# A change to a kernel

A Trainium2 kernel in Tile. Each change is traced through the code before it is run; then its result is given, and at the end why.

## The inputs

The reference program's inputs, by name, type and shape:

~~~text
L0_attn_a_x: float32 [4, 1024, 256]
L0_attn_a_kernel: float32 [3, 16, 256, 64]
L0_attn_a_WO: float32 [1, 1024, 256]
L0_attn_b_w_down_q: float32 [128, 256]
L0_attn_b_w_down_kv: float32 [128, 256]
L0_attn_b_w_up_q: float32 [1024, 128]
L0_attn_b_w_up_k: float32 [1024, 128]
L0_attn_b_w_up_v: float32 [1024, 128]
L0_attn_b_w_out: float32 [256, 1024]
L0_attn_b_ln_scale: float32 [256]
L0_attn_b_ln_bias: float32 [256]
L0_ffn_w1: float32 [256, 1024]
L0_ffn_b1: float32 [1024]
L0_ffn_w2: float32 [1024, 256]
L0_ffn_b2: float32 [256]
~~~

## The kernel

This version passes the check below.

~~~python
from contextlib import ExitStack
import concourse.bass as bass
import concourse.tile as tile
from concourse import mybir
from concourse.bass import ts
from concourse.masks import make_identity
from concourse._compat import with_exitstack
F32 = mybir.dt.float32
AF = mybir.ActivationFunctionType
ALU = mybir.AluOpType
AX = mybir.AxisListType
PSUM = bass.MemoryType.PSUM
P = 128
B, S, D = 4, 1024, 256
H, DH = 16, 64
F = 1024
NC = D // P
NT = S // P
NF = F // P
QB = 512
NQB = S // QB
TQ = QB // P
SQ = 32
NG = P // SQ
HB = 2
NHB = NT // HB
LAG = 4
EPS = 1e-5
@with_exitstack
def hybrid_block_kernel(
    ctx: ExitStack,
    tc: tile.TileContext,
    x, wqkv_a, wo_a, wdq, wdkv, wuq, wuk, wuv, wo_b, ln_s, ln_b, w1, b1, w2, b2,
    rope_cos, rope_sin, out,
):
    nc = tc.nc
    ctx.enter_context(tc.manual_schedule())
    const = ctx.enter_context(tc.tile_pool(name="const", bufs=1))
    small = ctx.enter_context(tc.tile_pool(name="small", bufs=6))
    ps_sc = ctx.enter_context(tc.tile_pool(name="ps_sc", bufs=3, space=PSUM))
    ps_av = ctx.enter_context(tc.tile_pool(name="ps_av", bufs=1, space=PSUM))
    ps_mm = ctx.enter_context(tc.tile_pool(name="ps_mm", bufs=1, space=PSUM))
    xv = x.rearrange("(b t p) d -> b p t d", p=P, t=NT)
    ov = out.rearrange("(b t p) d -> b p t d", p=P, t=NT)
    xs = [const.tile([P, NT, D], F32, tag=f"x{b}", name=f"x{b}") for b in range(B)]
    for h in range(NQB):
        nc.sync.dma_start(xs[0][:, ts(h, TQ), :], xv[0, :, ts(h, TQ), :])
    ident = const.tile([P, P], F32, name="ident")
    make_identity(nc, ident)
    eps = const.tile([P, 1], F32, name="eps")
    nc.vector.memset(eps, EPS)
    b1_sb = const.tile([P, NF], F32, name="b1_sb")
    lns_sb = const.tile([P, NC], F32, name="lns_sb")
    lnb_sb = const.tile([P, NC], F32, name="lnb_sb")
    def load_rest():
        for b in range(1, B):
            nc.sync.dma_start(xs[b], xv[b])
        nc.gpsimd.dma_start(b1_sb, b1.rearrange("(c p) -> p c", p=P))
        nc.gpsimd.dma_start(lns_sb, ln_s.rearrange("(c p) -> p c", p=P))
        nc.gpsimd.dma_start(lnb_sb, ln_b.rearrange("(c p) -> p c", p=P))
    def row_stats(src, n):
        stats = small.tile([P, n, 6], F32, tag="stats", name="stats")
        mv = small.tile([P, n, 2], F32, tag="mv", name="mv")
        for t in range(n):
            nc.vector.bn_stats(stats[:, t, :], src[:, t, :])
            nc.vector.bn_aggr(mv[:, t, :], stats[:, t, :])
        return mv
    def inverse_std(mv, n):
        rstd = small.tile([P, n], F32, tag="rstd", name="rstd")
        nc.scalar.activation(rstd, mv[:, :, 1], AF.Sqrt, bias=eps)
        nc.vector.reciprocal(rstd, rstd)
        return rstd
    def normalize(dst, src, mv, rstd, n):
        for t in range(n):
            nc.vector.tensor_scalar(
                dst[:, t, :], src[:, t, :], mv[:, t, 0:1], rstd[:, t : t + 1],
                op0=ALU.subtract, op1=ALU.mult,
            )
    def transposed(dst, src, c, affine=None):
        tr = ps_mm.tile([P, TQ, P], F32, tag="mm", name="tr")
        for t in range(TQ):
            nc.tensor.transpose(tr[:, t, :], src[:, t, ts(c, P)], ident)
        trf = tr.rearrange("p t q -> p (t q)")
        if affine is None:
            nc.scalar.copy(dst[:, c, :], trf)
        else:
            nc.scalar.activation(
                dst[:, c, :], trf, AF.Identity,
                scale=affine[0][:, c : c + 1], bias=affine[1][:, c : c + 1],
            )
    def paired(out, parts):
        for i, (lhsT, rhs) in enumerate(parts):
            for j in range(2):
                nc.tensor.matmul(
                    out[ts(j, DH)], lhsT[:, ts(j, DH)], rhs,
                    start=(i == 0), stop=(i == len(parts) - 1),
                )
    def attention(prep_batch, prep_pair, wo_sb, stack):
        pool = lambda name, bufs: stack.enter_context(tc.tile_pool(name=name, bufs=bufs))
        pp, tp, ptp, otp, tmp = pool("p", 2), pool("T", 2), pool("pT", 2), pool("oT", 2), pool("tmp", 1)
        wp = pool("wide", 1)
        pairs = [(b, pr) for b in range(B) for pr in range(NF)]
        steps = [(g, qs) for g in range(len(pairs)) for qs in range(NT)]
        n = len(steps)
        before, after = {}, {}
        tiles = {}
        for g, (b, pr) in enumerate(pairs):
            if pr == 0:
                for k, f in prep_batch(b):
                    before.setdefault(NT * g - 3 * NT + k if g else -2, []).append(f)
            got, work = prep_pair(b, pr)
            tiles[g] = got
            for k, f in work:
                before.setdefault(NT * g - NT + k if g else -2, []).append(f)
        sc, probs, total, wide, T, pT, av, oT = {}, {}, {}, {}, {}, {}, {}, {}
        def scores(s):
            g, qs = steps[s]
            qT, kT = tiles[g]["qT"], tiles[g]["kT"]
            for j in range(2):
                sc[s, j] = ps_sc.tile([P, S], F32, tag="sc", name="sc")
            for m in range(S // 512):
                for j in range(2):
                    rows = slice(j * DH, (j + 1) * DH)
                    nc.tensor.matmul(
                        sc[s, j][:, ts(m, 512)], qT()[rows, ts(qs, P)], kT()[rows, ts(m, 512)],
                        start=True, stop=True,
                    )
        def exponentials(s):
            h, q = divmod(s, HB)
            if q == 0:
                total[h] = small.tile([P, HB, 2], F32, tag="total", name="total")
            p = probs[s] = pp.tile([P, 2, S], F32, tag="p", name="p")
            for j in range(2):
                nmax = small.tile([P, 1], F32, tag="nmax", name="nmax")
                nc.vector.tensor_reduce(nmax, sc[s, j], AX.X, ALU.max, negate=True)
                nc.scalar.activation(
                    p[:, j, :], sc.pop((s, j)), AF.Exp, bias=nmax,
                    accum_out=total[h][:, q, j : j + 1],
                )
        def turn(s):
            h, q = divmod(s, HB)
            if q == 0:
                T[h] = tp.tile([P, NG, HB, 2 * NT, SQ], F32, tag="T", name="T")
            nc.vector.transpose(
                T[h][:, :, q, :, :].rearrange("p c k i -> p k c i"),
                probs.pop(s).rearrange("p j (k c i) -> p (j k) c i", c=NG, i=SQ),
            )
            if q == HB - 1:
                pT[h] = ptp.tile([P, NG, HB, 2 * NT, SQ], F32, tag="pT", name="pT")
                for a in range(NG):
                    for c in range(NG):
                        nc.sync.dma_start(pT[h][ts(c, SQ), a], T[h][ts(a, SQ), c])
                T.pop(h)
                nc.vector.reciprocal(total[h], total[h])
        def weigh(h, part):
            g = HB * h // NT
            v = tiles[g]["v"]()
            if part == 0:
                t = total.pop(h)
                wide[h] = wp.tile([P, HB, 2, DH], F32, tag="wide", name="wide")
                nc.gpsimd.tensor_copy(wide[h], t.unsqueeze(3).to_broadcast([P, HB, 2, DH]))
                av[h] = ps_av.tile([P, 2, HB * P], F32, tag="av", name="av")
            for k in range(part * NT // 2, (part + 1) * NT // 2):
                for j in range(2):
                    nc.tensor.matmul(
                        av[h][ts(j, DH), 0, :], v[:, k, ts(j, DH)], pT[h][:, :, :, j * NT + k, :],
                        start=(k == 0), stop=(k == NT - 1),
                    )
            if part == 1:
                for q in range(HB):
                    paired(av[h][:, 1, ts(q, P)], [(wide[h][:, q].rearrange("p j d -> p (j d)"), ident)])
                wide.pop(h)
                both = tmp.tile([P, 2, HB * P], F32, tag="both", name="both")
                nc.scalar.copy(both, av.pop(h))
                oT[h] = otp.tile([P, HB * P], F32, tag="oT", name="oT")
                nc.gpsimd.tensor_tensor(
                    oT[h].rearrange("p (q a i) -> p a q i", a=NG, i=SQ),
                    both[:, 0].rearrange("p (a q i) -> p a q i", a=NG, i=SQ),
                    both[:, 1].rearrange("p (q a i) -> p a q i", a=NG, i=SQ),
                    op=ALU.mult,
                )
                pT.pop(h)
        def project(h):
            g, t0 = divmod(HB * h, NT)
            b, pr = pairs[g]
            po = ps_mm.tile([P, HB, D], F32, tag="mm", name="po")
            for t in range(HB):
                paired(po[:, t, :], [(oT[h][:, ts(t, P)], wo_sb[:, pr, :])])
            oT.pop(h)
            got = tmp.tile([P, HB, D], F32, tag="tmp", name="got")
            nc.scalar.copy(got, po)
            xd = xs[b][:, t0 : t0 + HB, :]
            nc.gpsimd.tensor_add(xd, xd, got)
        for s in range(-2, n + LAG + 3):
            for f in before.get(s, ()):
                f()
            if 0 <= s + 1 < n:
                scores(s + 1)
            if 0 <= s + 1 < n:
                exponentials(s + 1)
            if 0 <= s < n:
                turn(s)
            h, part = divmod(s - LAG, HB)
            if 0 <= h < n // HB:
                weigh(h, part)
            if part == 0 and 0 <= h - 1 < n // HB:
                project(h - 1)
    def ffn(store):
        with tc.tile_pool(name="fw", bufs=1) as fw, tc.tile_pool(name="fx", bufs=2) as fx, \
                tc.tile_pool(name="fh", bufs=2) as fh, tc.tile_pool(name="fg", bufs=2) as fg:
            w1_sb = fw.tile([P, NC, F], F32, name="w1_sb")
            w2_sb = fw.tile([P, NF, D], F32, name="w2_sb")
            b2_sb = fw.tile([P, D], F32, name="b2_sb")
            nc.gpsimd.dma_start(b2_sb, b2.partition_broadcast(P))
            nc.gpsimd.dma_start(w1_sb, w1.rearrange("(c p) f -> p c f", p=P))
            nc.gpsimd.dma_start(w2_sb, w2.rearrange("(c p) d -> p c d", p=P))
            def normed(b, qb):
                xb = xs[b][:, ts(qb, TQ), :]
                mv = row_stats(xb, TQ)
                rstd = inverse_std(mv, TQ)
                xn = fx.tile([P, TQ, D], F32, tag="xn", name="xn")
                normalize(xn, xb, mv, rstd, TQ)
                for t in range(TQ):
                    nc.gpsimd.tensor_add(xb[:, t, :], xb[:, t, :], b2_sb)
                hT = fh.tile([P, NC, QB], F32, tag="hT", name="hT")
                for c in range(NC):
                    transposed(hT, xn, c)
                return hT
            blocks = [(b, qb) for b in range(B) for qb in range(NQB)]
            hT = normed(*blocks[0])
            for n, (b, qb) in enumerate(blocks):
                gT = fg.tile([P, NF, QB], F32, tag="gT", name="gT")
                for f in range(NF):
                    ph = ps_sc.tile([P, QB], F32, tag="sc", name="ph")
                    for c in range(NC):
                        nc.tensor.matmul(
                            ph, w1_sb[:, c, ts(f, P)], hT[:, c, :],
                            start=(c == 0), stop=(c == NC - 1),
                        )
                    nc.scalar.activation(gT[:, f, :], ph, AF.Gelu, bias=b1_sb[:, f : f + 1])
                if n + 1 < len(blocks):
                    hT = normed(*blocks[n + 1])
                for t2 in range(TQ // 2):
                    po = ps_av.tile([P, 2, D], F32, tag="av", name="po")
                    for t in range(2):
                        for f in range(NF):
                            nc.tensor.matmul(
                                po[:, t, :], gT[:, f, ts(2 * t2 + t, P)], w2_sb[:, f, :],
                                start=(f == 0), stop=(f == NF - 1),
                            )
                    t0 = qb * TQ + 2 * t2
                    xd = xs[b][:, t0 : t0 + 2, :]
                    nc.vector.tensor_add(xd, xd, po)
                if store:
                    nc.sync.dma_start(ov[b, :, ts(qb, TQ), :], xs[b][:, ts(qb, TQ), :])
    with ExitStack() as st:
        pool = lambda name, bufs: st.enter_context(tc.tile_pool(name=name, bufs=bufs))
        wa, hp, xp, qkp, vp = pool("wa", 1), pool("ha", 2), pool("xa", 1), pool("qk", 2), pool("v", 2)
        wqkv_sb = wa.tile([P, 3, NC, F], F32, name="wqkv_sb")
        wo_sb = wa.tile([P, NF, D], F32, name="wo_sb")
        for i in (1, 0, 2):
            nc.gpsimd.dma_start(wqkv_sb[:, i], wqkv_a[i].rearrange("(c p) f -> p c f", p=P))
        nc.gpsimd.dma_start(wo_sb, wo_a.rearrange("(c p) d -> p c d", p=P))
        load_rest()
        scale_a = 1.0 / (DH * DH * H)
        hTs = {}
        def batch_a(b):
            work = []
            for qb in range(NQB):
                xb = xs[b][:, ts(qb, TQ), :]
                k = {}
                def first(xb=xb, k=k):
                    k["mv"] = row_stats(xb, TQ)
                def second(k=k):
                    k["rstd"] = inverse_std(k["mv"], TQ)
                def third(xb=xb, k=k):
                    k["xn"] = xp.tile([P, TQ, D], F32, tag="xn", name="xn")
                    normalize(k["xn"], xb, k["mv"], k["rstd"], TQ)
                def turned(c, k=k, qb=qb):
                    if c == 0:
                        hTs[b, qb] = hp.tile([P, NC, QB], F32, tag=f"hT{qb}", name=f"hT{qb}")
                    transposed(hTs[b, qb], k["xn"], c)
                work += [(8 * qb, first), (8 * qb + 1, second), (8 * qb + 2, third)]
                work += [(8 * qb + 4 + c, lambda c=c, f=turned: f(c)) for c in range(NC)]
            return work
        def pair_a(b, pr):
            made = {}
            def qk(i, qb):
                name = ("qT", "kT")[i]
                if qb == 0:
                    made[name] = qkp.tile([P, S], F32, tag=name, name=name)
                pq = ps_mm.tile([P, QB], F32, tag="mm", name="pq")
                paired(pq, [(wqkv_sb[:, i, c, ts(pr, P)], hTs[b, qb][:, c, :]) for c in range(NC)])
                dst = made[name][:, ts(qb, QB)]
                if i == 0:
                    nc.scalar.mul(dst, pq, scale_a)
                else:
                    nc.scalar.copy(dst, pq)
            def values(qb):
                if qb == 0:
                    made["v"] = vp.tile([P, NT, P], F32, tag="v", name="v")
                pv = ps_mm.tile([P, TQ, P], F32, tag="mm", name="pv")
                for t in range(TQ):
                    paired(pv[:, t, :], [
                        (hTs[b, qb][:, c, ts(t, P)], wqkv_sb[:, 2, c, ts(pr, P)]) for c in range(NC)
                    ])
                nc.scalar.copy(made["v"][:, ts(qb, TQ), :], pv)
            work = [(2 * (1 - i) + qb, lambda i=i, qb=qb: qk(i, qb)) for i in (1, 0) for qb in range(NQB)]
            work += [(4 + qb, lambda qb=qb: values(qb)) for qb in range(NQB)]
            return {name: lambda name=name: made[name] for name in ("qT", "kT", "v")}, work
        attention(batch_a, pair_a, wo_sb, st)
    ffn(store=False)
    with ExitStack() as st:
        pool = lambda name, bufs: st.enter_context(tc.tile_pool(name=name, bufs=bufs))
        wb, hp, xp, rp = pool("wb", 1), pool("hb", 2), pool("xb", 1), pool("rope", 2)
        cp, qkp, vp = pool("cb", 1), pool("qk", 2), pool("v", 2)
        wd_sb = wb.tile([P, 2, NC, P], F32, name="wd_sb")
        wu_sb = wb.tile([P, 3, F], F32, name="wu_sb")
        wsw_sb = wb.tile([P, 2, F], F32, name="wsw_sb")
        wo_sb = wb.tile([P, NF, D], F32, name="wo_sb")
        cos_sb = wb.tile([P, S], F32, name="cos_sb")
        sin_sb = wb.tile([P, S], F32, name="sin_sb")
        for i, w in enumerate((wdq, wdkv)):
            nc.sync.dma_start(wd_sb[:, i], w.rearrange("(c p) r -> p c r", p=P))
        for i, w in enumerate((wuq, wuk, wuv)):
            nc.sync.dma_start(wu_sb[:, i, :], w)
        for j in range(2):
            nc.sync.dma_start(cos_sb[j * DH : (j + 1) * DH, :], rope_cos)
            nc.sync.dma_start(sin_sb[j * DH : (j + 1) * DH, :], rope_sin)
        nc.sync.dma_start(wo_sb, wo_b.rearrange("(c p) d -> p c d", p=P))
        for i in range(2):
            src = wu_sb[:, i, :].rearrange("p (n two) -> p n two", two=2)
            dst = wsw_sb[:, i, :].rearrange("p (n two) -> p n two", two=2)
            nc.gpsimd.tensor_copy(dst[:, :, 0], src[:, :, 1])
            nc.gpsimd.tensor_copy(dst[:, :, 1], src[:, :, 0])
        scale_b = 1.0 / 8.0
        cs = {}
        def batch_b(b):
            work = []
            for qb in range(NQB):
                xb = xs[b][:, ts(qb, TQ), :]
                k = {}
                def first(xb=xb, k=k):
                    mv = row_stats(xb, TQ)
                    k["mv"], k["rstd"] = mv, inverse_std(mv, TQ)
                def second(xb=xb, k=k):
                    x1 = k["x1"] = xp.tile([P, TQ, D], F32, tag="x1", name="x1")
                    normalize(x1, xb, k["mv"], k["rstd"], TQ)
                    nc.gpsimd.tensor_add(xb, xb, x1)
                def third(k=k):
                    mv = row_stats(k["x1"], TQ)
                    k["mv"], k["rstd"] = mv, inverse_std(mv, TQ)
                def fourth(k=k):
                    normalize(k["x1"], k["x1"], k["mv"], k["rstd"], TQ)
                def turned(c, k=k):
                    if c == 0:
                        k["hT"] = hp.tile([P, NC, QB], F32, tag="hT", name="hT")
                    transposed(k["hT"], k["x1"], c, affine=(lns_sb, lnb_sb))
                def down(i, k=k, qb=qb):
                    if qb == 0:
                        cs[b, i] = cp.tile([P, S], F32, tag=f"c{i}", name=f"c{i}")
                    pc = ps_mm.tile([P, QB], F32, tag="mm", name="pc")
                    paired(pc, [(wd_sb[:, i, c, :], k["hT"][:, c, :]) for c in range(NC)])
                    nc.scalar.copy(cs[b, i][:, ts(qb, QB)], pc)
                work += [(8 * qb + m, f) for m, f in enumerate((first, second, third, fourth))]
                work += [(8 * qb + 4 + c, lambda c=c, f=turned: f(c)) for c in range(NC)]
                work += [(2 * NT + 1 - i, lambda i=i, f=down: f(i)) for i in range(2)]
            return work
        def pair_b(b, pr):
            made = {}
            def qk(i, m):
                name = ("qT", "kT")[i]
                if m == 0:
                    made[name] = qkp.tile([P, S], F32, tag=name, name=name)
                cols = ts(m, QB // 2)
                pq = ps_mm.tile([P, 2, QB // 2], F32, tag="mm", name="pq")
                for r, w in enumerate((wu_sb, wsw_sb)):
                    paired(pq[:, r, :], [(w[:, i, ts(pr, P)], cs[b, i][:, cols])])
                dst = made[name][:, cols]
                t2 = rp.tile([P, 2, QB // 2], F32, tag="t2", name="t2")
                nc.scalar.mul(t2, pq, (scale_b, 1.0)[i])
                nc.gpsimd.tensor_mul(dst, t2[:, 0, :], cos_sb[:, cols])
                nc.gpsimd.tensor_mul(t2[:, 1, :], t2[:, 1, :], sin_sb[:, cols])
                nc.gpsimd.tensor_add(dst, dst, t2[:, 1, :])
            def values(qb):
                if qb == 0:
                    made["v"] = vp.tile([P, NT, P], F32, tag="v", name="v")
                pv = ps_mm.tile([P, TQ, P], F32, tag="mm", name="pv")
                for t in range(TQ):
                    paired(pv[:, t, :], [(cs[b, 1][:, ts(qb * TQ + t, P)], wu_sb[:, 2, ts(pr, P)])])
                nc.scalar.copy(made["v"][:, ts(qb, TQ), :], pv)
            work = [(m + 4 * (1 - i), lambda i=i, m=m: qk(i, m)) for i in (1, 0) for m in range(2 * NQB)]
            work += [(4 + 2 * qb, lambda qb=qb: values(qb)) for qb in range(NQB)]
            return {name: lambda name=name: made[name] for name in ("qT", "kT", "v")}, work
        attention(batch_b, pair_b, wo_sb, st)
    ffn(store=True)
def _rope_tables():
    import numpy as np
    base = 10000.0
    inv_freq = 1.0 / base ** (np.arange(0, DH, 2, dtype=np.float32) / DH)
    freqs = np.outer(np.arange(S, dtype=np.float32), inv_freq)
    cos = np.concatenate([np.cos(freqs), np.cos(freqs)], -1)[:, ::2]
    sin = np.concatenate([np.sin(freqs), np.sin(freqs)], -1)[:, ::2]
    cos = np.repeat(cos.T, 2, axis=0)
    sin = np.repeat(sin.T, 2, axis=0)
    sin[0::2] *= -1.0
    return cos.astype(np.float32), sin.astype(np.float32)
def kernel(**inputs):
    import numpy as np
    import concourse.bacc as bacc
    from concourse.bass_utils import run_bass_kernel_spmd
    given = {k: np.asarray(v) for k, v in inputs.items()}
    a, b, f = "L0_attn_a_", "L0_attn_b_", "L0_ffn_"
    cos, sin = _rope_tables()
    laid = {
        "x": given[a + "x"].reshape(B * S, D),
        "wqkv_a": given[a + "kernel"].transpose(0, 2, 1, 3).reshape(3, D, F),
        "wo_a": given[a + "WO"][0].reshape(DH, H, D).transpose(1, 0, 2).reshape(F, D),
        "wdq": given[b + "w_down_q"].T,
        "wdkv": given[b + "w_down_kv"].T,
        "wuq": given[b + "w_up_q"].T,
        "wuk": given[b + "w_up_k"].T,
        "wuv": given[b + "w_up_v"].T,
        "wo_b": given[b + "w_out"].T,
        "ln_s": given[b + "ln_scale"],
        "ln_b": given[b + "ln_bias"],
        "w1": given[f + "w1"],
        "b1": given[f + "b1"],
        "w2": given[f + "w2"],
        "b2": given[f + "b2"],
        "rope_cos": cos,
        "rope_sin": sin,
    }
    nc = bacc.Bacc("TRN2", target_bir_lowering=False, num_devices=1)
    arrays, args = {}, []
    for name, v in laid.items():
        arrays[f"in_{name}"] = v = np.ascontiguousarray(v)
        args.append(
            nc.dram_tensor(f"in_{name}", v.shape, mybir.dt.from_np(v.dtype), kind="ExternalInput").ap()
        )
    args.append(nc.dram_tensor("out_0", (B * S, D), F32, kind="ExternalOutput").ap())
    with tile.TileContext(nc) as tc:
        hybrid_block_kernel(tc, *args)
    r = run_bass_kernel_spmd(nc, [arrays], core_ids=[0])
    return r.results[0]["out_0"].reshape(B, S, D)
~~~

## The check

Each version is built for the chip and then run in the instruction-level simulator with its race detector on. The run must end, and the outputs must be finite and agree with the reference within bounds. A version can fail by a data race, a semaphore race, a deadlock, NaN or inf, wrong values, a read of memory that it has not written, or a refusal by the build. The simulator fills memory that was never written with NaN and refuses most reads of bytes that still belong to an earlier tile. Tile gives a tile its slot at its first write; tiles of one tag take their slots in the order in which the code first writes them, while other ready work may be reordered; a deadlock over slots is found when the kernel is built.

## Change 1, to the kernel above

~~~diff
--- before.py
+++ after.py
@@ -24,7 +24,7 @@
 NG = P // SQ
 HB = 2
 NHB = NT // HB
-LAG = 4
+LAG = 5
 EPS = 1e-5
 @with_exitstack
 def hybrid_block_kernel(
@@ -38,8 +38,7 @@
     const = ctx.enter_context(tc.tile_pool(name="const", bufs=1))
     small = ctx.enter_context(tc.tile_pool(name="small", bufs=6))
     ps_sc = ctx.enter_context(tc.tile_pool(name="ps_sc", bufs=3, space=PSUM))
-    ps_av = ctx.enter_context(tc.tile_pool(name="ps_av", bufs=1, space=PSUM))
-    ps_mm = ctx.enter_context(tc.tile_pool(name="ps_mm", bufs=1, space=PSUM))
+    ps_mm = ctx.enter_context(tc.tile_pool(name="ps_mm", bufs=2, space=PSUM))
     xv = x.rearrange("(b t p) d -> b p t d", p=P, t=NT)
     ov = out.rearrange("(b t p) d -> b p t d", p=P, t=NT)
     xs = [const.tile([P, NT, D], F32, tag=f"x{b}", name=f"x{b}") for b in range(B)]
@@ -92,7 +91,7 @@
         for i, (lhsT, rhs) in enumerate(parts):
             for j in range(2):
                 nc.tensor.matmul(
-                    out[ts(j, DH)], lhsT[:, ts(j, DH)], rhs,
+                    out[ts(j, DH)], lhsT[:, ts(j, DH)], rhs[j],
                     start=(i == 0), stop=(i == len(parts) - 1),
                 )
     def attention(prep_batch, prep_pair, wo_sb, stack):
@@ -102,17 +101,18 @@
         pairs = [(b, pr) for b in range(B) for pr in range(NF)]
         steps = [(g, qs) for g in range(len(pairs)) for qs in range(NT)]
         n = len(steps)
-        before, after = {}, {}
+        pieces = {}
         tiles = {}
         for g, (b, pr) in enumerate(pairs):
             if pr == 0:
-                for k, f in prep_batch(b):
-                    before.setdefault(NT * g - 3 * NT + k if g else -2, []).append(f)
-            got, work = prep_pair(b, pr)
-            tiles[g] = got
-            for k, f in work:
-                before.setdefault(NT * g - NT + k if g else -2, []).append(f)
-        sc, probs, total, wide, T, pT, av, oT = {}, {}, {}, {}, {}, {}, {}, {}
+                for k, place, f in prep_batch(b):
+                    at = (NT * g - 3 * NT + k, place) if g else (-2, 0)
+                    pieces.setdefault(at, []).append(f)
+            tiles[g], work = prep_pair(b, pr)
+            for k, place, f in work:
+                at = (NT * g - NT + k, place) if g else (-2, 0)
+                pieces.setdefault(at, []).append(f)
+        sc, probs, total, T, pT, oT = {}, {}, {}, {}, {}, {}
         def scores(s):
             g, qs = steps[s]
             qT, kT = tiles[g]["qT"], tiles[g]["kT"]
@@ -152,59 +152,54 @@
                         nc.sync.dma_start(pT[h][ts(c, SQ), a], T[h][ts(a, SQ), c])
                 T.pop(h)
                 nc.vector.reciprocal(total[h], total[h])
-        def weigh(h, part):
-            g = HB * h // NT
-            v = tiles[g]["v"]()
-            if part == 0:
-                t = total.pop(h)
-                wide[h] = wp.tile([P, HB, 2, DH], F32, tag="wide", name="wide")
-                nc.gpsimd.tensor_copy(wide[h], t.unsqueeze(3).to_broadcast([P, HB, 2, DH]))
-                av[h] = ps_av.tile([P, 2, HB * P], F32, tag="av", name="av")
-            for k in range(part * NT // 2, (part + 1) * NT // 2):
-                for j in range(2):
-                    nc.tensor.matmul(
-                        av[h][ts(j, DH), 0, :], v[:, k, ts(j, DH)], pT[h][:, :, :, j * NT + k, :],
-                        start=(k == 0), stop=(k == NT - 1),
-                    )
-            if part == 1:
-                for q in range(HB):
-                    paired(av[h][:, 1, ts(q, P)], [(wide[h][:, q].rearrange("p j d -> p (j d)"), ident)])
-                wide.pop(h)
-                both = tmp.tile([P, 2, HB * P], F32, tag="both", name="both")
-                nc.scalar.copy(both, av.pop(h))
-                oT[h] = otp.tile([P, HB * P], F32, tag="oT", name="oT")
-                nc.gpsimd.tensor_tensor(
-                    oT[h].rearrange("p (q a i) -> p a q i", a=NG, i=SQ),
-                    both[:, 0].rearrange("p (a q i) -> p a q i", a=NG, i=SQ),
-                    both[:, 1].rearrange("p (q a i) -> p a q i", a=NG, i=SQ),
-                    op=ALU.mult,
-                )
-                pT.pop(h)
+        def weigh(h):
+            v = tiles[HB * h // NT]["v"]()
+            t = total.pop(h)
+            wide = wp.tile([P, HB, 2, DH], F32, tag="wide", name="wide")
+            nc.gpsimd.tensor_copy(wide, t.unsqueeze(3).to_broadcast([P, HB, 2, DH]))
+            av = ps_mm.tile([P, 2, HB * P], F32, tag="mm", name="av")
+            paired(av[:, 0], [
+                (v[:, k], [pT[h][:, :, :, j * NT + k, :] for j in range(2)]) for k in range(NT)
+            ])
+            pT.pop(h)
+            for q in range(HB):
+                paired(av[:, 1, ts(q, P)], [(wide[:, q].rearrange("p j d -> p (j d)"), [ident] * 2)])
+            both = tmp.tile([P, 2, HB * P], F32, tag="both", name="both")
+            nc.scalar.copy(both, av)
+            oT[h] = otp.tile([P, HB * P], F32, tag="oT", name="oT")
+            nc.gpsimd.tensor_tensor(
+                oT[h].rearrange("p (q a i) -> p a q i", a=NG, i=SQ),
+                both[:, 0].rearrange("p (a q i) -> p a q i", a=NG, i=SQ),
+                both[:, 1].rearrange("p (q a i) -> p a q i", a=NG, i=SQ),
+                op=ALU.mult,
+            )
         def project(h):
             g, t0 = divmod(HB * h, NT)
             b, pr = pairs[g]
             po = ps_mm.tile([P, HB, D], F32, tag="mm", name="po")
             for t in range(HB):
-                paired(po[:, t, :], [(oT[h][:, ts(t, P)], wo_sb[:, pr, :])])
+                paired(po[:, t, :], [(oT[h][:, ts(t, P)], [wo_sb[:, pr, :]] * 2)])
             oT.pop(h)
             got = tmp.tile([P, HB, D], F32, tag="tmp", name="got")
             nc.scalar.copy(got, po)
             xd = xs[b][:, t0 : t0 + HB, :]
             nc.gpsimd.tensor_add(xd, xd, got)
-        for s in range(-2, n + LAG + 3):
-            for f in before.get(s, ()):
+        for s in range(-2, n + LAG + 2):
+            for f in pieces.get((s, 0), ()):
                 f()
             if 0 <= s + 1 < n:
                 scores(s + 1)
+            h, second = divmod(s - LAG + 1, HB)
+            if not second and 0 <= h - 1 < n // HB:
+                project(h - 1)
+            for f in pieces.get((s, 1), ()):
+                f()
             if 0 <= s + 1 < n:
                 exponentials(s + 1)
             if 0 <= s < n:
                 turn(s)
-            h, part = divmod(s - LAG, HB)
-            if 0 <= h < n // HB:
-                weigh(h, part)
-            if part == 0 and 0 <= h - 1 < n // HB:
-                project(h - 1)
+            if second and 0 <= h < n // HB:
+                weigh(h)
     def ffn(store):
         with tc.tile_pool(name="fw", bufs=1) as fw, tc.tile_pool(name="fx", bufs=2) as fx, \
                 tc.tile_pool(name="fh", bufs=2) as fh, tc.tile_pool(name="fg", bufs=2) as fg:
@@ -241,7 +236,7 @@
                 if n + 1 < len(blocks):
                     hT = normed(*blocks[n + 1])
                 for t2 in range(TQ // 2):
-                    po = ps_av.tile([P, 2, D], F32, tag="av", name="po")
+                    po = ps_mm.tile([P, 2, D], F32, tag="mm", name="po")
                     for t in range(2):
                         for f in range(NF):
                             nc.tensor.matmul(
@@ -280,8 +275,8 @@
                     if c == 0:
                         hTs[b, qb] = hp.tile([P, NC, QB], F32, tag=f"hT{qb}", name=f"hT{qb}")
                     transposed(hTs[b, qb], k["xn"], c)
-                work += [(8 * qb, first), (8 * qb + 1, second), (8 * qb + 2, third)]
-                work += [(8 * qb + 4 + c, lambda c=c, f=turned: f(c)) for c in range(NC)]
+                work += [(8 * qb + m, 0, f) for m, f in enumerate((first, second, third))]
+                work += [(8 * qb + 4 + 2 * c, 0, lambda c=c, f=turned: f(c)) for c in range(NC)]
             return work
         def pair_a(b, pr):
             made = {}
@@ -290,23 +285,29 @@
                 if qb == 0:
                     made[name] = qkp.tile([P, S], F32, tag=name, name=name)
                 pq = ps_mm.tile([P, QB], F32, tag="mm", name="pq")
-                paired(pq, [(wqkv_sb[:, i, c, ts(pr, P)], hTs[b, qb][:, c, :]) for c in range(NC)])
+                paired(pq, [
+                    (wqkv_sb[:, i, c, ts(pr, P)], [hTs[b, qb][:, c, :]] * 2) for c in range(NC)
+                ])
                 dst = made[name][:, ts(qb, QB)]
                 if i == 0:
                     nc.scalar.mul(dst, pq, scale_a)
                 else:
                     nc.scalar.copy(dst, pq)
-            def values(qb):
-                if qb == 0:
+            def values(m):
+                if m == 0:
                     made["v"] = vp.tile([P, NT, P], F32, tag="v", name="v")
-                pv = ps_mm.tile([P, TQ, P], F32, tag="mm", name="pv")
-                for t in range(TQ):
+                pv = ps_mm.tile([P, 2, P], F32, tag="mm", name="pv")
+                for t in range(2):
+                    qb, tt = divmod(2 * m + t, TQ)
                     paired(pv[:, t, :], [
-                        (hTs[b, qb][:, c, ts(t, P)], wqkv_sb[:, 2, c, ts(pr, P)]) for c in range(NC)
+                        (hTs[b, qb][:, c, ts(tt, P)], [wqkv_sb[:, 2, c, ts(pr, P)]] * 2)
+                        for c in range(NC)
                     ])
-                nc.scalar.copy(made["v"][:, ts(qb, TQ), :], pv)
-            work = [(2 * (1 - i) + qb, lambda i=i, qb=qb: qk(i, qb)) for i in (1, 0) for qb in range(NQB)]
-            work += [(4 + qb, lambda qb=qb: values(qb)) for qb in range(NQB)]
+                nc.scalar.copy(made["v"][:, ts(m, 2), :], pv)
+            work = [
+                (4 * (1 - i) + 2 * qb, 0, lambda i=i, qb=qb: qk(i, qb)) for i in (1, 0) for qb in range(NQB)
+            ]
+            work += [(2 * m, 1, lambda m=m: values(m)) for m in range(NT // 2)]
             return {name: lambda name=name: made[name] for name in ("qT", "kT", "v")}, work
         attention(batch_a, pair_a, wo_sb, st)
     ffn(store=False)
@@ -360,11 +361,11 @@
                     if qb == 0:
                         cs[b, i] = cp.tile([P, S], F32, tag=f"c{i}", name=f"c{i}")
                     pc = ps_mm.tile([P, QB], F32, tag="mm", name="pc")
-                    paired(pc, [(wd_sb[:, i, c, :], k["hT"][:, c, :]) for c in range(NC)])
+                    paired(pc, [(wd_sb[:, i, c, :], [k["hT"][:, c, :]] * 2) for c in range(NC)])
                     nc.scalar.copy(cs[b, i][:, ts(qb, QB)], pc)
-                work += [(8 * qb + m, f) for m, f in enumerate((first, second, third, fourth))]
-                work += [(8 * qb + 4 + c, lambda c=c, f=turned: f(c)) for c in range(NC)]
-                work += [(2 * NT + 1 - i, lambda i=i, f=down: f(i)) for i in range(2)]
+                work += [(8 * qb + m, 0, f) for m, f in enumerate((first, second, third, fourth))]
+                work += [(8 * qb + 4 + 2 * c, 0, lambda c=c, f=turned: f(c)) for c in range(NC)]
+                work += [(2 * NT + 2 * (1 - i), 0, lambda i=i, f=down: f(i)) for i in range(2)]
             return work
         def pair_b(b, pr):
             made = {}
@@ -375,22 +376,26 @@
                 cols = ts(m, QB // 2)
                 pq = ps_mm.tile([P, 2, QB // 2], F32, tag="mm", name="pq")
                 for r, w in enumerate((wu_sb, wsw_sb)):
-                    paired(pq[:, r, :], [(w[:, i, ts(pr, P)], cs[b, i][:, cols])])
+                    paired(pq[:, r, :], [(w[:, i, ts(pr, P)], [cs[b, i][:, cols]] * 2)])
                 dst = made[name][:, cols]
                 t2 = rp.tile([P, 2, QB // 2], F32, tag="t2", name="t2")
                 nc.scalar.mul(t2, pq, (scale_b, 1.0)[i])
                 nc.gpsimd.tensor_mul(dst, t2[:, 0, :], cos_sb[:, cols])
                 nc.gpsimd.tensor_mul(t2[:, 1, :], t2[:, 1, :], sin_sb[:, cols])
                 nc.gpsimd.tensor_add(dst, dst, t2[:, 1, :])
-            def values(qb):
-                if qb == 0:
+            def values(m):
+                if m == 0:
                     made["v"] = vp.tile([P, NT, P], F32, tag="v", name="v")
-                pv = ps_mm.tile([P, TQ, P], F32, tag="mm", name="pv")
-                for t in range(TQ):
-                    paired(pv[:, t, :], [(cs[b, 1][:, ts(qb * TQ + t, P)], wu_sb[:, 2, ts(pr, P)])])
-                nc.scalar.copy(made["v"][:, ts(qb, TQ), :], pv)
-            work = [(m + 4 * (1 - i), lambda i=i, m=m: qk(i, m)) for i in (1, 0) for m in range(2 * NQB)]
-            work += [(4 + 2 * qb, lambda qb=qb: values(qb)) for qb in range(NQB)]
+                pv = ps_mm.tile([P, 2, P], F32, tag="mm", name="pv")
+                for t in range(2):
+                    lhsT = cs[b, 1][:, ts(2 * m + t, P)]
+                    paired(pv[:, t, :], [(lhsT, [wu_sb[:, 2, ts(pr, P)]] * 2)])
+                nc.scalar.copy(made["v"][:, ts(m, 2), :], pv)
+            work = [
+                (4 * (1 - i) + 2 * (m // 2), m % 2, lambda i=i, m=m: qk(i, m))
+                for i in (1, 0) for m in range(2 * NQB)
+            ]
+            work += [(2 * m, 1, lambda m=m: values(m)) for m in range(NT // 2)]
             return {name: lambda name=name: made[name] for name in ("qT", "kT", "v")}, work
         attention(batch_b, pair_b, wo_sb, st)
     ffn(store=True)
~~~

### Trace

1. The diff, in order.
 - `LAG` goes from 4 to 5.
 - `ps_av` goes; `ps_mm` gets `bufs=2`, tag `mm`.
 - `paired` reads `rhs[j]`, so every caller must pass a pair.
 - `before` becomes `pieces`, keyed by `(step, place)`; work items become triples.
 - `weigh(h, part)` becomes `weigh(h)`, with `av` on tag `mm` and `wide` a local.
 - `project` passes pairs.
 - The main loop is reordered: place 0, scores, project, place 1, exponentials, turn, weigh.
 - The FFN `po` moves to tag `mm`.
 - `batch_a` and `batch_b` space out `turned` and `down`.
 - `pair_a` and `pair_b` split `values` into four parts at `(2 * m, 1)` and move the `qk` times. This touches tag `v` (pool `v`, bufs 2), tags `qT` and `kT`, and `mm`.

2. PSUM space. `sc` is [128, 1024] fp32, 4096 bytes, times 3 = 12288. `mm` is at most 2048 bytes (`av` is 2·256·4, `po` is 2·256·4), times 2 = 4096. The total is 16384 bytes, which is exactly the 8 banks of 2 KiB that the Trainium skill's PSUM page gives per partition. It fits.

3. `rhs[j]` callers. `weigh` passes a list over j and `[ident] * 2`; `project` passes `[wo_sb[:, pr, :]] * 2`; both `qk`, both `values` and `down` pass `[...] * 2`. The FFN and `transposed` do not call `paired`. In `weigh`, `v[:, k]` is [128, 128] and is sliced by `ts(j, DH)`, the same operand as before. No caller is left out.

4. Accumulation in `av`. Does the start flag of `av[:, 1]` harm `av[:, 0]` in the same bank? All k = 0..7 of `av[:, 0]` are issued before the `wide` matmuls. The PSUM page says such a matmul clears bits and not data, and TensorE writes land in issue order. The first sum is complete by then, so its data stays. The two j halves lie in different quadrants. Closed.

5. Loop times. `divmod(s - 4, 2)` puts `weigh(h)` at s = 2h + 5 and `project(h)` at s = 2h + 6. First trips: `weigh(0)` at s = 5, `project(0)` at 6. With n = 256 and h up to 127, the last ones come at 259 and 260; the range ends at 262. Every block is weighed and projected.

6. Ready times of operands. For pair g the pieces sit at 8g − 8 + k. `kT` comes at k = 0, 2 and `qT` at k = 4, 6; `scores(8g)` runs at s = 8g − 1. In layer b, `down(1)` is at batch offset 16, the same key as pair offset 0, and `prep_batch` appends before `prep_pair`, so `cs[b, 1]` is written before `qk(1, 0)`. `down(0)` at 18 precedes `qT` at pair offset 4. `cs` has one slot: the old batch's last read is at 64b + 54 and the new first write at 64b + 56. All in order.

7. `qT` and `kT`, two slots each. `kT` of g + 1 is first written at s = 8g; `kT` of g − 1 is last read by `scores(8g - 1)`, at s = 8g − 2. Closed.

8. `pT`, two slots. `pT[h+2]` is first written in `turn(2h + 5)`, just before `weigh(h)` in the same trip. Can that jam? The writer is a DMA on the sync queue; `weigh(h)` on TensorE needs only `pT[h]`, loaded at 2h + 1. The DMA waits and the matmuls proceed, provided `av` gets a `mm` slot. No cycle from this pair alone.

9. `v`, two slots. Who still reads the old tile when the new one is first written? The write is `nc.scalar.copy(made["v"][:, ts(m, 2), :], pv)`, and `work += [(2 * m, 1, ...)]` puts m = 0 of pair g + 1 at s = 8g. The last reader of pair g − 1 is `weigh(4g - 1)`, at s = 2(4g − 1) + 5 = 8g + 3. Take g = 1: `v` of pair 0 was written at s = −2 and `v` of pair 1 at s = 0, so both slots are held. `v` of pair 2 is first written at s = 8, while `weigh(3)` reads `v` of pair 0 at s = 11. The copy must wait for work that stands three steps later. In the old code `values(0)` was at k = 4, thus at s = 12, after `weigh(3, 1)` at s = 11.

10. Does that wait resolve? In queue order: the scalar queue stops at the copy of s = 8, ahead of `exponentials(9)`. `scores(9)` at s = 8 takes two of three `sc` slots; `scores(10)` at s = 9 takes the third and then needs one freed by `exponentials(9)`, which is behind the stopped copy. TensorE halts there and never reaches `weigh(3)` at s = 11.

11. Could reordering of ready work rescue it, by letting other scalar work pass the waiting copy? The `pv` of s = 8 holds one `mm` slot until its copy runs. The `mm` tiles that follow in code order are `av` of `weigh(2)` at s = 9, then `kT`'s `pq`, `po` of `project(2)` and the second `pv` at s = 10. The first three can pass through the other slot, but the second `pv` is also copied into `v` of pair 2, so it holds that slot too. At s = 11, `av` of `weigh(3)` comes next on tag `mm` and finds both slots taken by the two `pv` tiles. They wait for `v` of pair 0; that waits for `weigh(3)`; `weigh(3)` waits for `mm`. First writes of one tag keep code order, so `av` cannot go ahead of the second `pv`. The cycle closes on this route as well.

12. Remaining places. `otp` holds `oT[h]` from 2h + 5 to 2h + 6: fine. `total` has six slots and about four live: fine. In the FFN, `tr` is drained by ScalarE and `po` by VectorE, each in code order, with two `mm` slots: no cycle. `x1` and `xn` are last read at offset 6 and rewritten from 9 or 10: fine.

13. Weighing. Operands, banks and arithmetic hold up. The fault is the earlier `values` against two `v` slots with the later `weigh`: a circular wait over tags `v` and `mm`, first met at s = 8 to 11 of layer a and independent of the order chosen. Wrong values or stale reads would need the slot to be granted while a reader is pending, which slot tracking does not do. The forecast is a deadlock, found when the kernel is built.

Verdict before the run: it deadlocks (chance of passing: 4 in 100).

### Result

The version deadlocked.

~~~text
DeadlockException: Deadlock detected!
Tile v_615 (needed by I-625, InstTensorCopy from kernel.py::306) is waiting for a slot of tag 'v' (without tag= or offset=, a tile's tag is its name) of pool 'v' (bufs=2); all of that tag's slots are held by v_218, v_286.
Tile sc_636 (needed by I-638, InstMatmult from kernel.py::124) is waiting for a slot of tag 'sc' (without tag= or offset=, a tile's tag is its name) of pool 'ps_sc' (bufs=3); all of that tag's slots are held by sc_601, sc_602, sc_635.
If the tiles on a line above must be live at the same time, raise bufs= for their tag or give some of them another tag.
  line 447, in kernel: with tile.TileContext(nc) as tc:
~~~

## Trying a fix

Step 9 found the slot fault and step 10 its queue route: v_615 is pair 2's tile at s = 8, v_218 and v_286 are pairs 0 and 1; sc_601 and sc_602 are scores(9), sc_635 and sc_636 scores(10). Pieces at 4 to 7 clear weigh(4g - 1) in both layers.

~~~diff
--- before.py
+++ after.py
@@ -308,5 +308,5 @@
                 (4 * (1 - i) + 2 * qb, 0, lambda i=i, qb=qb: qk(i, qb)) for i in (1, 0) for qb in range(NQB)
             ]
-            work += [(2 * m, 1, lambda m=m: values(m)) for m in range(NT // 2)]
+            work += [(4 + m, 1, lambda m=m: values(m)) for m in range(NT // 2)]
             return {name: lambda name=name: made[name] for name in ("qT", "kT", "v")}, work
         attention(batch_a, pair_a, wo_sb, st)
@@ -396,5 +396,5 @@
                 for i in (1, 0) for m in range(2 * NQB)
             ]
-            work += [(2 * m, 1, lambda m=m: values(m)) for m in range(NT // 2)]
+            work += [(4 + m, 1, lambda m=m: values(m)) for m in range(NT // 2)]
             return {name: lambda name=name: made[name] for name in ("qT", "kT", "v")}, work
         attention(batch_b, pair_b, wo_sb, st)
~~~

The first write of v for pair g + 1 moves to s = 8g + 4, one step after weigh(4g - 1). The last part runs at 8g + 7, before weigh(4g + 4) at 8g + 13. In layer b the last read of cs is at 64b + 55 and its rewrite at 64b + 56. No memory is added. The remaining risk is a cycle over the two mm slots that the first fault hid; none appears in the code order. Chance of passing: 90 in 100.

The patched version passed the check.

The pass bears out that with the first write of `v` after `weigh(4g - 1)` the build meets no wait over `v` that cannot end in either layer, and no cycle over `mm` appeared. The message showed the fault in layer a alone; that layer b had it too is read from its code; neither hunk was tested alone, and the patched version was not run on a chip. The patch cures the fault for the check. It gives up the early start of `values` and the two-step spacing of its parts. A third `v` slot would break the same wait, at 4096 bytes per partition, but it was not run. The tiles of layer b already add up to about 207 KiB per partition, and the Trainium skill's SBUF page gives about 208 KiB as usable, so by that count it does not fit there.

## Why change 1 failed

The deciding rule, from the stated check, is that a tile takes its slot at its first write and waits while all slots of its tag are held. `LAG` alone is not the cause: the last read of pair 0's `v` falls at s = 11 in both versions. The starting kernel was protected by `(4 + qb, ...)` in layer a and `(4 + 2 * qb, ...)` in layer b, which put the first write at s = 12.

On a chip. The build stops while the instructions are being ordered, so no program exists and nothing reaches a chip.

The trace in hindsight. The forecast of a deadlock was right, and steps 9 and 10 decided it; both hold.

Step 13 calls it "a circular wait over tags `v` and `mm`". The message names tags `v` and `sc`, as step 10 had it.

Step 11 took up the case that ready work might pass the waiting copy; its `mm` cycle was not met in the run, and the message does not show it. The trace named no fault outside `v`, and the patched version met none.

To carry over. When a producer is moved earlier or a last reader later in a software-pipelined loop, compute for a middle trip the step of its tile's first write and the step of the last read of the tile `bufs` generations back. If the write comes first, then under `tc.manual_schedule()`, as in this kernel, follow what queues behind it on its engine to see whether that reader can still be reached.
